# A change to a kernel

A Trainium2 kernel in raw Bass. Each change is traced through the code before it is run; then its result is given, and at the end why.

## The inputs

From the reference program:

~~~python
kernel_name = 'mk_prb_d1_jaxref_r8_938b06'
~~~

The reference program's inputs, by name, type and shape:

~~~text
L0_attn_x: float32 [16, 256, 128]
L0_attn_ln1_w: float32 [128]
L0_attn_ln1_b: float32 [128]
L0_attn_Wqk: float32 [32, 128]
L0_attn_bqk: float32 [32]
L0_attn_Wv: float32 [256, 128]
L0_attn_bv: float32 [256]
L0_attn_Wg: float32 [256, 128]
L0_attn_bg: float32 [256]
L0_attn_Wo: float32 [128, 256]
L0_attn_bo: float32 [128]
L0_attn_ln2_w: float32 [128]
L0_attn_ln2_b: float32 [128]
L0_attn_gamma: float32 [4, 32]
L0_attn_beta: float32 [4, 32]
L0_attn_pos_emb: float32 [65]
L0_ffn_W_r: float32 [128, 128]
L0_ffn_W_k: float32 [128, 128]
L0_ffn_W_v: float32 [128, 128]
L0_ffn_mu_r: float32 [128]
L0_ffn_mu_k: float32 [128]
~~~

## The kernel

This version passes the check below. Parts that the changes do not touch are left out, as marked.

~~~python
from contextlib import ExitStack
import concourse.bass as bass
from concourse import mybir
ALU = mybir.AluOpType
ACT = mybir.ActivationFunctionType
AXIS = mybir.AxisListType
F32 = mybir.dt.float32
BF16 = mybir.dt.bfloat16
F32R = mybir.dt.float32r
P = 128
SEQ = 256
D = 128
QK = 32
E = 256
EC = E // P
GROUP = 64
HG = P // GROUP
UNIT = 512
NB = UNIT // SEQ
NT = UNIT // P
NG = UNIT // GROUP
NX = 4
BLOCK = 32
HT = NT // 2
MAX_REL = 32
WARM = 13
# ... lines 27 to 34 stand in the diff
C_FLIP = C_ALL = 416
def block_kernel(nc, x, weights, vectors, rows, consts, out):
    tokens = x.shape[0] * x.shape[1]
    units = tokens // UNIT
    final = units - 1
    assert x.shape[1] == SEQ and tokens % UNIT == 0 and units >= NX
    x_units = x.rearrange("(u b) (t p) d -> u p (b t) d", b=NB, p=P)
    out_units = out.rearrange("(u b) (t p) d -> u p (b t) d", b=NB, p=P)
    ratio_rows = nc.dram_tensor("ratio_rows", (2, UNIT), F32, kind="Internal").ap()
    with ExitStack() as ctx:
        def sb(name, shape, dt=F32):
            return ctx.enter_context(nc.sbuf_tensor(name, shape, dt))
        def sem(name):
            return ctx.enter_context(nc.semaphore(name))
        w = sb("w", [P, W_ALL])
        vec = sb("vec", [P, V_ALL])
        cst = sb("cst", [P, C_ALL])
        row = sb("row", [P, R_ALL])
        bv = sb("bv", [1, E])
# ... lines 54 to 59 stand in the diff
        whi = sb("whi", [P, W_O], F32R)
        wlo = sb("wlo", [P, W_O], F32R)
        ln1b_wide = sb("ln1b_wide", [P, P])
        pbias = sb("pbias", [P, EC + 1])
        wo = sb("wo", [P, EC, D])
        wo_sum = sb("wo_sum", [P, EC])
        bo_sum = sb("bo_sum", [P, 1])
        bo = sb("bo", [P, D])
# ... lines 68 to 75 left out
        Q = [sb(f"Q{p}", [P, UNIT]) for p in range(2)]
# ... lines 77 to 79 left out
        xhi = sb("xhi", [P, UNIT], F32R)
        xlo = sb("xlo", [P, UNIT], F32R)
        xn0 = sb("xn0", [P, NT, D])
        xnT = sb("xnT", [P, NB, SEQ + 1])
        step = sb("step", [P, NB, SEQ])
        xr = sb("xr", [P, NB, SEQ])
        xk = sb("xk", [P, NB, SEQ])
        kr = sb("kr", [P, UNIT])
        kact = sb("kact", [P, UNIT])
        rt = sb("rt", [P, UNIT])
# ... lines 90 to 97 stand in the diff
        lk = sb("lk", [P, NT, QK])
        v = sb("v", [P, NT, E])
        g = [sb(f"g{p}", [P, EC, UNIT]) for p in range(2)]
        a1 = sb("a1", [P, NT, GROUP])
        a2 = sb("a2", [P, NT, P])
        kvs = sb("kvs", [3 * QK, NB, E], F32R)
        lqs = sb("lqs", [3 * QK, UNIT], F32R)
        gated = sb("gated", [P, EC, UNIT])
        squared = sb("squared", [P, D])
        power = sb("power", [P, NT])
        st2 = sb("st2", [P, NT, 6])
        mv2 = sb("mv2", [P, NT, 2])
        var3 = sb("var3", [P, NT])
        rstd3 = sb("rstd3", [P, NT])
        o1 = sb("o1", [P, NT, D])
        Y = [sb(f"Y{p}", [P, NT, D]) for p in range(2)]
        ps = ctx.enter_context(nc.psum_tensor("ps", [P, 8, 512], F32))
        ln2w, ln2b = row[:, R_LN2W:R_LN2W + D], row[:, R_LN2B:R_LN2B + D]
# ... lines 116 to 133 stand in the diff
        x_loaded = [sem(f"x_loaded{b}") for b in range(NX)]
        q_stored = sem("q_stored")
        q_loaded = [sem(f"q_loaded{p}") for p in range(2)]
        k_copied, lq_copied = sem("k_copied"), sem("lq_copied")
        y_stored = [sem(f"y_stored{p}") for p in range(2)]
        setup_pool, idle_ready, heads_built = sem("setup_pool"), sem("idle_ready"), sem("heads_built")
        ln1b_ready, wf_ready = sem("ln1b_ready"), sem("wf_ready")
        w_split, pbias_done, pbias_ready = sem("w_split"), sem("pbias_done"), sem("pbias_ready")
        row_done, row_ready = sem("row_done"), sem("row_ready")
# ... lines 143 to 151 left out
        xhi_ready, xlo_ready, xnT_ready = sem("xhi_ready"), sem("xlo_ready"), sem("xnT_ready")
        step_ready, mix_ready = sem("step_ready"), sem("mix_ready")
        qk_done, s_ready, Z_ready = sem("qk_done"), sem("s_ready"), sem("Z_ready")
        heads_done, lk_done = sem("heads_done"), sem("lk_done")
        heads_ready, lk_ready = sem("heads_ready"), sem("lk_ready")
        g_done, g_ready, v_done, v_ready = sem("g_done"), sem("g_ready"), sem("v_done"), sem("v_ready")
        scores_done, a1_ready, a2_ready = sem("scores_done"), sem("a1_ready"), sem("a2_ready")
        k_done, kr_ready, kact_ready = sem("k_done"), sem("kr_ready"), sem("kact_ready")
        r_done, rt_ready = sem("r_done"), sem("rt_ready")
        ffnv_done, ffn_ready = sem("ffnv_done"), sem("ffn_ready")
        xb_ready, rest_ready = sem("xb_ready"), sem("rest_ready")
        kv_done, kvh_ready, kv_ready = sem("kv_done"), sem("kvh_ready"), sem("kv_ready")
# ... lines 164 to 181 left out
        def _(sp):
            def load(n):
                if n >= NX:
                    sp.wait_ge(xa_ready, NT * (n - NX + 1))
                    sp.wait_ge(xb_ready, n - NX + 1)
                sp.dma_start(X[n % NX][:], x_units[n]).then_inc(x_loaded[n % NX], 16)
            def store_ratio(n):
                sp.wait_ge(qT_ready, n)
                if n >= 3:
                    sp.wait_ge(q_loaded[n % 2], 16 * ((n - 1) // 2))
                blocks = ratio_rows[n % 2].rearrange("(t b j) -> b t j", t=NT, j=BLOCK)
                for b in range(P // BLOCK):
                    sp.dma_start(blocks[b], qT[n % 2][b * BLOCK:b * BLOCK + NT, :]).then_inc(q_stored, 16)
            def spread_ratio(n):
                sp.wait_ge(q_stored, 16 * (P // BLOCK) * n)
                if n >= 3:
                    sp.wait_ge(xnT_ready, n - 1)
                sp.dma_start(Q[n % 2][:], ratio_rows[n % 2:n % 2 + 1, :].to_broadcast([P, UNIT])
                             ).then_inc(q_loaded[n % 2], 16)
            def store(n):
                sp.wait_ge(y_ready, NT * (n + 1))
                sp.dma_start(out_units[n], Y[n % 2][:]).then_inc(y_stored[n % 2], 16)
# ... lines 204 to 212 stand in the diff
            skewed = bass.AP(rows.tensor, R_POS, [[1, GROUP], [0, NG], [1, GROUP]])
            sp.dma_start(qb[GROUP:P, :].rearrange("p (c i) -> p c i", c=NG), skewed
                         ).then_inc(bias_loaded, 16)
            sp.dma_start(w[:, W_O:W_ALL], weights[:, W_O:W_ALL]).then_inc(w_rest_loaded, 16)
            load(2)
            load(3)
            store_ratio(1)
            spread_ratio(1)
            for u in range(units):
                if u:
                    store(u - 1)
                if u + 2 < units:
                    store_ratio(u + 2)
                    spread_ratio(u + 2)
                if u + NX < units:
                    load(u + NX)
            for t in range(0, NT, 2):
                store_tile(sp, t)
            for p in range(2):
                stores = (units + 1 - p) // 2 + (NT - 1 if p == final % 2 else 0)
                sp.wait_ge(y_stored[p], 16 * stores)
        @block.gpsimd
        def _(pool):
            pool.memset(ones[:], 1.0).then_inc(setup_pool, 1)
            pool.memset(mhalf[:], -0.5).then_inc(setup_pool, 1)
            pool.memset(idle[:], 1.0).then_inc(idle_ready, 1)
            for b in range(NB):
                pool.memset(xnT[:, b, 0:1], 0.0).then_inc(setup_pool, 1)
            pool.memset(a2[:], 0.0).then_inc(setup_pool, 1)
            pool.memset(kb[0:QK, :], 0.0).then_inc(setup_pool, 1)
            pool.memset(q[:], 0.0).then_inc(setup_pool, 1)
            pool.wait_ge(idle_ready, 1)
            pool.wait_ge(setup_pool, 5 + NB)
# ... lines 246 to 253 left out
            def shifts(n):
# ... lines 255 to 258 left out
                pool.tensor_tensor(shift[:], minus[n % 2][:], rstd[n % 2][:, 1, :], ALU.mult
                                   ).then_inc(shift_ready, 1)
            def half_ratios(n):
# ... lines 262 to 264 left out
                pool.tensor_tensor(q_half[:], rstd[n % 2][:, 0, :], var[n % 2][:, 1, :], ALU.mult
                                   ).then_inc(q_half_ready, 1)
            def ratios(n):
                pool.wait_ge(q_half_ready, n)
                if n >= 2:
                    pool.wait_ge(qT_ready, n - 1)
                pool.tensor_tensor(q[:, 0:NT], q_half[:], rstd[n % 2][:, 1, :], ALU.mult
                                   ).then_inc(q_ready, 1)
            def steps(n):
                pool.wait_ge(xnT_ready, n + 1)
                if n:
                    pool.wait_ge(mix_ready, 2 * n)
# ... lines 277 to 288 stand in the diff
                if n:
                    pool.wait_ge(att_done, EC * n)
                pool.tensor_tensor(lqs[QK:2 * QK, :], qb[0:QK, :], lqs[0:QK, :].bitcast(F32),
                                   ALU.subtract).then_inc(lq_ready, 1)
                pool.wait_ge(lq_ready, n + 1)
            def residuals(u):
                pool.wait_ge(row_loaded, 16)
                wait_input(pool, u)
                if u:
                    pool.wait_ge(rest_ready, u)
                pool.tensor_tensor(xb[:], X[u % NX][:], ln2b.unsqueeze(1).to_broadcast([P, NT, D]),
                                   ALU.add).then_inc(xb_ready, 1)
            def squares(u):
# ... lines 302 to 304 left out
                pool.tensor_tensor(kact[:], kr[:], kr[:], ALU.mult).then_inc(kact_ready, 1)
            def rests(u):
                pool.wait_ge(ffn_ready, u + 1)
# ... lines 308 to 312 left out
            def rstd3s(u):
                pool.wait_ge(var3_ready, u + 1)
                if u:
                    pool.wait_ge(y_ready, NT * u)
                pool.tensor_tensor(rstd3[:], var3[:], mhalf[:, 0, :], ALU.pow).then_inc(rstd3_ready, 1)
            pool.wait_ge(var_ready, 2)
            for half, ready in ((1, first_rstd_ready), (0, rstd_ready)):
                pool.tensor_tensor(rstd[0][:, half, :], var[0][:, half, :], mhalf[:, half, :], ALU.pow
# ... lines 321 to 330 stand in the diff
            steps(0)
            pool.wait_ge(mix_ready, 2)
            low_queries(0, step_ready, 1)
            for u in range(units):
                if u:
                    rstd3s(u - 1)
                    residuals(u)
                if u + 2 < units:
# ... lines 339 to 341 left out
                if u + 1 < units:
                    rotary_inputs(u + 1)
                    steps(u + 1)
                if u + 2 < units:
# ... lines 346 to 350 left out
                if u + 1 < units:
# ... lines 352 to 354 left out
            for h in range(2):
                half = slice(h * HT, (h + 1) * HT)
# ... lines 357 to 360 left out
        def _(dve):
# ... lines 362 to 368 left out
            def variances(n):
# ... lines 370 to 379 left out
                dve.tensor_scalar(var[n % 2][:, 1, :], mv[n % 2][:, :, 1], 1.0 + EPS, EPS * EPS, ALU.mult,
                                  ALU.add).then_inc(var_ready, 1)
                if n >= 2:
                    if n >= 3:
                        dve.wait_ge(shift_ready, n - 2)
                    dve.tensor_scalar(minus[n % 2][:], mv[n % 2][:, :, 0], -1.0, None, ALU.mult
                                      ).then_inc(minus_ready, 1)
            def normalize(n):
# ... lines 388 to 392 left out
                for t in range(NT):
                    dve.tensor_scalar(xa[:, t, :], X[n][:, t, :], mv[n][:, t, 0:1],
                                      rstd[n][:, 1, t:t + 1], ALU.subtract, ALU.mult).then_inc(xa_ready, 1)
            def normalize_mixed():
                dve.wait_ge(rstd_ready, 1)
                for t in range(NT):
                    dve.tensor_scalar(xn0[:, t, :], X[0][:, t, :], mv[0][:, t, 0:1],
                                      rstd[0][:, 0, t:t + 1], ALU.subtract, ALU.mult).then_inc(xn_ready, 1)
            def transposed_mixed():
                dve.wait_ge(xnT_done, 1)
                dve.wait_ge(setup_pool, 5 + NB)
                dve.tensor_copy(xnT[:, :, 1:SEQ + 1], p_r.rearrange("p (b n) -> p b n", b=NB)
                                ).then_inc(xnT_ready, 1)
# ... lines 406 to 410 left out
            def low_part(n):
# ... lines 412 to 414 left out
                dve.tensor_tensor(xlo[:], p_xa(n), xhi[:].bitcast(F32), ALU.subtract
                                  ).then_inc(xlo_ready, 1)
            def rescale(n):
# ... lines 418 to 420 left out
                dve.tensor_tensor(xnT[:, :, 1:SEQ + 1], p_xa(n).rearrange("p (b n) -> p b n", b=NB),
                                  Q[n % 2][:].rearrange("p (b n) -> p b n", b=NB), ALU.mult
                                  ).then_inc(xnT_ready, 1)
            def mix(n):
# ... lines 425 to 427 left out
                dve.scalar_tensor_tensor(out=xk[:], in0=step[:], scalar=vec[:, V_MUK:V_MUK + 1],
                                         in1=xnT[:, :, 0:SEQ], op0=ALU.mult, op1=ALU.add
# ... lines 430 to 432 left out
                dve.scalar_tensor_tensor(out=xr[:], in0=step[:], scalar=vec[:, V_MUR:V_MUR + 1],
                                         in1=xnT[:, :, 0:SEQ], op0=ALU.mult, op1=ALU.add
                                         ).then_inc(mix_ready, 1)
            def linear_keys(u):
# ... lines 437 to 439 left out
                dve.tensor_copy(lk[:].rearrange("p t d -> p (t d)"), p_lk[:, 0:NT * QK]
                                ).then_inc(lk_ready, 1)
            def low_kv(u):
                for b in range(NB):
                    dve.wait_ge(kvh_ready, NB * u + b + 1)
                    dve.scalar_tensor_tensor(out=kvs[2 * QK:3 * QK, b, :],
                                             in0=p_kv[2 * b * QK:(2 * b + 1) * QK, 0:E],
                                             scalar=1.0 / SEQ, in1=kvs[0:QK, b, :].bitcast(F32),
                                             op0=ALU.mult, op1=ALU.subtract).then_inc(kv_ready, 1)
            def gate(u):
                dve.wait_ge(g_ready, EC * (u + 1))
                if u:
                    dve.wait_ge(o_done, u)
                for c in range(EC):
                    dve.wait_ge(att_done, EC * u + c + 1)
                    dve.tensor_tensor(gated[:, c, :], p_att[:, c, :], g[u % 2][:, c, :], ALU.mult
                                      ).then_inc(gated_ready, 1)
            def feed_forward(u):
                dve.wait_ge(rt_ready, u + 1)
# ... lines 459 to 461 left out
                dve.scalar_tensor_tensor(out=ffn[:], in0=rt[:], scalar=1.0, in1=p_ffn,
                                         op0=ALU.add, op1=ALU.mult).then_inc(ffn_ready, 1)
            def out_norm(u):
                dve.wait_ge(o_done, u + 1)
                for t in range(NT):
                    dve.bn_stats(st2[:, t, :], p_o[:, t * D:(t + 1) * D]).then_inc(stats3_ready, 1)
# ... lines 468 to 474 left out
                dve.tensor_tensor(o1[:], p_o.rearrange("p (t d) -> p t d", t=NT),
                                  ln2w.unsqueeze(1).to_broadcast([P, NT, D]), ALU.mult
                                  ).then_inc(o1_ready, 1)
            def normalized(u, t):
                dve.scalar_tensor_tensor(out=Y[u % 2][:, t, :], in0=o1[:, t, :],
                                         scalar=rstd3[:, t:t + 1], in1=rest[:, t * D:(t + 1) * D],
                                         op0=ALU.mult, op1=ALU.add).then_inc(y_ready, 1)
# ... lines 482 to 489 left out
            def split_weights():
                dve.wait_ge(w_split, 1)
                dve.scalar_tensor_tensor(out=wlo[:], in0=w[:, 0:W_O], scalar=vec[:, V_LN1W:V_LN1W + 1],
                                         in1=whi[:].bitcast(F32), op0=ALU.mult, op1=ALU.subtract
                                         ).then_inc(w_split, 1)
            def wide_columns():
                dve.wait_ge(idle_ready, 1)
                dve.wait_ge(vec_loaded, 16)
                dve.tensor_scalar(ln1b_wide[:], idle[:], 0.0, vec[:, V_LN1B:V_LN1B + 1], ALU.mult, ALU.add
                                  ).then_inc(ln1b_ready, 1)
            def column_biases():
                dve.wait_ge(pbias_done, 1)
                dve.tensor_tensor(pbias[:], vec[:, V_BG:V_BG + EC + 1], p_column,
                                  ALU.add).then_inc(pbias_ready, 1)
            def output_means():
                dve.wait_ge(w_rest_loaded, 16)
                dve.tensor_reduce(wo_sum[:], w[:, W_O:W_O + EC * D].rearrange("p (c d) -> p c d", c=EC),
                                  AXIS.X, ALU.add).then_inc(sums_ready, 1)
                dve.wait_ge(row_loaded, 16)
                dve.tensor_reduce(bo_sum[:], row[:, R_BO:R_BO + D], AXIS.X, ALU.add).then_inc(sums_ready, 1)
                dve.wait_ge(sums_ready, 2)
                dve.tensor_scalar(wo_sum[:], wo_sum[:], -1.0 / D, None, ALU.mult).then_inc(means_ready, 1)
                dve.tensor_scalar(bo_sum[:], bo_sum[:], -1.0 / D, None, ALU.mult).then_inc(means_ready, 1)
            stats(0)
            variances(0)
            wide_columns()
            normalize(0)
            split_weights()
            column_biases()
# ... lines 519 to 529 stand in the diff
            transposed_mixed()
            stats(2)
            mix(0)
            for u in range(units):
                if u == 0:
                    linear_keys(0)
                    low_part(1)
                    variances(2)
# ... lines 538 to 540 left out
                else:
                    if u + 2 < units:
# ... lines 543 to 546 left out
                    if u + 1 < units:
# ... lines 548 to 551 left out
                if u + 1 < units:
                    gate(u)
                    if u + 2 < units:
# ... lines 555 to 558 left out
            dve.wait_ge(g_ready, EC * (u + 1))
            dve.wait_ge(o_done, u)
            dve.wait_ge(att_done, EC * (u + 1))
            for b in range(NB):
                at = slice(b * SEQ, (b + 1) * SEQ)
                for c in range(EC):
                    dve.tensor_tensor(gated[:, c, at], p_att[:, c, at], g[u % 2][:, c, at], ALU.mult
                                      ).then_inc(gated_ready, 1)
            feed_forward(u)
            for h in range(2):
                half = slice(h * HT, (h + 1) * HT)
# ... lines 570 to 572 left out
                dve.tensor_scalar(var3[:, half], power[:, half], 1.0 / D, EPS, ALU.mult, ALU.add
                                  ).then_inc(var3_ready, 1)
                dve.tensor_tensor(o1[:, half, :],
                                  p_last[h][:, h * HT * D:(h + 1) * HT * D].rearrange("p (t d) -> p t d", t=HT),
                                  ln2w.unsqueeze(1).to_broadcast([P, HT, D]), ALU.mult).then_inc(o1_ready, 1)
# ... lines 578 to 586 left out
        def _(act):
            def normalize(n):
                act.wait_ge(shift_ready, n - 1)
                act.wait_ge(xaT_done, n)
                for t in range(NT):
                    act.activation(xa[:, t, :], X[n % NX][:, t, :], ACT.Identity,
                                   bias=shift[:, t:t + 1], scale=rstd[n % 2][:, 1, t:t + 1]
                                   ).then_inc(xa_ready, 1)
            def high_part(n):
                act.wait_ge(xaT_done, n + 1)
                if n:
                    act.wait_ge(v_done, 2 * n)
                act.activation(xhi[:], p_xa(n), ACT.Identity).then_inc(xhi_ready, 1)
            def silu_qk(n):
# ... lines 601 to 626 stand in the diff
                              ).then_inc(lq_copied, 16)
            def silu_gate(n):
                for c in range(EC):
                    act.wait_ge(g_done, EC * n + c + 1)
                    if n >= 2:
                        act.wait_ge(gated_ready, EC * (n - 1))
                    act.activation(g[n % 2][:, c, :], p_g[:, c, :], ACT.Silu, bias=pbias[:, c:c + 1]
                                   ).then_inc(g_ready, 1)
                    if n and c == 0:
                        copy_queries(n)
            def value_biases(n):
                for h in range(2):
                    if n:
                        act.wait_ge(gated_ready, EC * (n - 1) + h + 1)
                    act.activation(p_v[:, h, :].rearrange("p (t e) -> p t e", t=2),
                                   row[:, R_BV:R_BV + E].unsqueeze(1).to_broadcast([P, 2, E]),
                                   ACT.Identity).then_inc(vbias_ready, 1)
            def silu_values(u):
                for h in range(2):
                    act.wait_ge(v_done, 2 * u + h + 1)
                    if u:
                        act.wait_ge(att_done, EC * u)
                    act.activation(v[:, 2 * h:2 * h + 2, :].rearrange("p t e -> p (t e)"),
                                   p_v[:, h, :], ACT.Silu).then_inc(v_ready, 1)
# ... lines 651 to 654 left out
            def scores_square(u):
                act.wait_ge(a1_ready, u + 1)
                if u:
                    act.wait_ge(att_done, EC * u)
                else:
                    act.wait_ge(setup_pool, 5 + NB)
                for h in range(HG):
                    at = slice(h * GROUP, (h + 1) * GROUP)
                    act.activation(a2[at, :, at], a1[at, :, :], ACT.Square).then_inc(a2_ready, 1)
# ... lines 664 to 668 left out
            def sigmoid(u):
                act.wait_ge(r_done, u + 1)
                if u:
                    act.wait_ge(ffn_ready, u)
                act.activation(rt[:], p_r, ACT.Tanh, scale=0.5).then_inc(rt_ready, 1)
            def high_kv(u):
                act.wait_ge(kv_done, u + 1)
                if u:
                    act.wait_ge(att_done, EC * u)
                for b in range(NB):
                    act.activation(kvs[0:2 * QK, b, :], p_kv[2 * b * QK:2 * (b + 1) * QK, 0:E],
                                   ACT.Identity, scale=1.0 / SEQ).then_inc(kvh_ready, 1)
            def centre_output():
                act.wait_ge(w_rest_loaded, 16)
                act.activation(wf[:], w[:, W_F:W_F + D], ACT.Identity, scale=0.5).then_inc(wf_ready, 1)
                act.wait_ge(means_ready, 2)
                for c in range(EC):
                    act.activation(wo[:, c, :], w[:, W_O + c * D:W_O + (c + 1) * D], ACT.Identity,
                                   bias=wo_sum[:, c:c + 1]).then_inc(wo_ready, 1)
                act.activation(bo[:], row[:, R_BO:R_BO + D], ACT.Identity, bias=bo_sum[:, 0:1]
                               ).then_inc(wo_ready, 1)
            def output_bias(u, banks):
                act.wait_ge(wo_ready, EC + 1)
# ... lines 692 to 694 left out
                for h, bank in enumerate(banks):
                    if bank is p_k:
                        act.wait_ge(kr_ready, u + 1)
                    act.activation(bank[:, h * share * D:(h + 1) * share * D].rearrange(
                                       "p (t d) -> p t d", t=share),
                                   bo[:].unsqueeze(1).to_broadcast([P, share, D]),
                                   ACT.Identity).then_inc(obias_ready, 1)
            act.dma_start(X[0][:, HT:NT, :], x_units[0][:, HT:NT, :]).then_inc(first_loaded[1], 16)
            act.dma_start(vec[:], vectors).then_inc(vec_loaded, 16)
            act.dma_start(ident, consts[:, C_ID:C_ID + P]).then_inc(ident_loaded, 16)
            act.dma_start(bv[:], rows[R_BV:R_BV + E].unsqueeze(0)).then_inc(bv_loaded, 16)
            act.wait_ge(setup_pool, 2)
            act.activation(table[:], mhalf[:, 0, 0:1], ACT.Silu)
            act.dma_start(cst[:, C_ROPE:C_ALL], consts[:, C_ROPE:C_ALL]).then_inc(cst_loaded, 16)
            act.dma_start(row[:, R_BO:R_ALL], rows[R_BO:R_ALL].unsqueeze(0).to_broadcast([P, R_ALL - R_BO])
                          ).then_inc(row_loaded, 16)
            act.wait_ge(vec_loaded, 16)
            act.wait_ge(w_loaded, 16)
            act.activation(whi[:], w[:, 0:W_O], ACT.Identity, scale=vec[:, V_LN1W:V_LN1W + 1]
                           ).then_inc(w_split, 1)
            act.wait_ge(row_done, 1)
            act.activation(row[:, R_BV:R_BV + E], p_row, ACT.Identity).then_inc(row_ready, 1)
            high_part(0)
            act.wait_ge(row_ready, 1)
# ... lines 719 to 723 left out
            for u in range(units):
                silu_values(u)
                if u == 0:
                    copy_queries(0)
                scores_relu(u)
                if u + 1 < units:
                    high_part(u + 1)
                scores_square(u)
                keys_relu(u)
                sigmoid(u)
# ... lines 734 to 739 stand in the diff
                    normalize(u + 2)
                output_bias(u, [p_o] if u < final else p_last)
                if u + 1 < units:
                    move_heads(u + 1)
                    silu_gate(u + 1)
                    value_biases(u + 1)
            for t in range(NT):
                h = t // HT
                if t % HT == 0:
                    act.wait_ge(o_done, units + h)
                if t:
                    act.wait_ge(power_ready, t)
                act.activation(squared[:], p_last[h][:, t * D:(t + 1) * D], ACT.Square,
                               accum_out=power[:, t:t + 1]).then_inc(power_ready, 1)
            for t in range(1, NT, 2):
                store_tile(act, t)
        @block.tensor
        def _(pe):
            def tile(t):
                return slice(t * P, (t + 1) * P)
            def warm_up():
                pe.wait_ge(idle_ready, 1)
                for i in range(WARM):
                    pe.matmul(ps[:, (0, 1, 6)[i % 3], :], idle[:],
                              idle[:].unsqueeze(1).to_broadcast([P, NT, P]), start=True, stop=True)
            def column_products():
# ... lines 766 to 774 stand in the diff
                pe.wait_ge(bv_loaded, 16)
                pe.wait_ge(setup_pool, 5 + NB)
                pe.matmul(p_row, ln1b_wide[:], w[:, W_V:W_V + E], start=True, stop=False)
                pe.matmul(p_row, ones[:], bv[:], start=False, stop=True).then_inc(row_done, 1)
            def transposes_mixed():
                pe.wait_ge(xlo_ready, 1)
                for t in range(NT):
                    pe.wait_ge(xn_ready, t + 1)
                    last = pe.transpose(p_r[:, tile(t)], xn0[:, t, :], ident)
                last.then_inc(xnT_done, 1)
            def transposes(n):
                if n:
                    pe.wait_ge(g_ready, EC * n - 1)
                for t in range(NT):
# ... lines 789 to 822 stand in the diff
                    pe.wait_ge(vbias_ready, 2 * n + h + 1)
                    for t in range(2):
                        at = tile(2 * h + t)
                        dst = p_v[:, h, t * E:(t + 1) * E]
                        pe.matmul(dst, xhi[:, at], whi[:, wv], start=False, stop=False, skip_group_check=True)
                        pe.matmul(dst, xhi[:, at], wlo[:, wv], start=False, stop=False, skip_group_check=True)
                        last = pe.matmul(dst, xlo[:, at], whi[:, wv], start=False, stop=True,
                                         skip_group_check=True)
                    last.then_inc(v_done, 1)
            def scores(u):
                if u == 0:
# ... lines 834 to 842 stand in the diff
                        at = slice(t * P + h * GROUP, t * P + (h + 1) * GROUP)
                        last = pe.matmul(p_scores[h * GROUP:(h + 1) * GROUP, t * GROUP:(t + 1) * GROUP],
# ... lines 845 to 851 stand in the diff
                last.then_inc(lk_done, 1)
            def mix_keys(u):
                pe.wait_ge(w_rest_loaded, 16)
                pe.wait_ge(g_ready, EC * (u + 1))
                pe.wait_ge(mix_ready, 2 * u + 1)
# ... lines 857 to 866 stand in the diff
                                     w[:, W_R:W_R + D], start=True, stop=True)
# ... lines 868 to 874 stand in the diff
                            last = pe.matmul(p_kv[r * QK:(r + 1) * QK, 0:E], lk[:, 2 * b + t, :],
                                             v[:, 2 * b + t, :], start=(t == 0), stop=(t == 1))
                last.then_inc(kv_done, 1)
            def quadratic(u):
                pe.wait_ge(a2_ready, HG * (u + 1))
                for c in range(EC):
                    for t in range(NT):
                        pe.matmul(p_att[:, c, tile(t)], v[:, t, c * P:(c + 1) * P], a2[:, t, :],
                                  start=(t == 0), stop=False, skip_group_check=True)
            def linear(u):
                pe.wait_ge(lq_ready, u + 1)
                pe.wait_ge(lq_copied, 16 * (u + 1))
                pe.wait_ge(kv_ready, NB * (u + 1))
                for c in range(EC):
                    for b in range(NB):
                        last = pe.matmul(p_att[:, c, b * SEQ:(b + 1) * SEQ], kvs[:, b, c * P:(c + 1) * P],
                                         lqs[:, b * SEQ:(b + 1) * SEQ], start=False, stop=True,
                                         skip_group_check=True)
                    last.then_inc(att_done, 1)
            def mix_values(u):
                pe.wait_ge(wf_ready, 1)
                pe.wait_ge(rt_ready, u + 1)
                pe.wait_ge(kact_ready, u + 1)
                for t in range(NT):
                    last = pe.matmul(p_ffn[:, tile(t)], kact[:, tile(t)], wf[:], start=True, stop=True)
                last.then_inc(ffnv_done, 1)
            def project_output(u, banks):
                pe.wait_ge(wo_ready, EC + 1)
                share = NT // len(banks)
                for h, bank in enumerate(banks):
                    pe.wait_ge(obias_ready, u + h + 1)
                    pe.wait_ge(gated_ready, EC * (u + 1 + h))
                    for t in range(h * share, (h + 1) * share):
                        for c in range(EC):
                            last = pe.matmul(bank[:, tile(t)], gated[:, c, tile(t)], wo[:, c, :],
                                             start=False, stop=(c == EC - 1), skip_group_check=True)
                    last.then_inc(o_done, 1)
            warm_up()
            column_products()
            row_product()
            pe.wait_ge(ident_loaded, 16)
            transposes(0)
# ... lines 917 to 922 stand in the diff
            for u in range(units):
                scores(u)
                linear_keys(u)
                if u + 1 < units:
                    transposes(u + 1)
                mix_keys(u)
                receptance(u)
                if u + 1 < units:
# ... lines 931 to 934 left out
                if u + 1 < units:
# ... lines 936 to 938 left out
                project_output(u, [p_o] if u < final else p_last)
                if u + 1 < units:
                    project_values(u + 1)
def constants():
    import numpy as np
    half = QK // 2
    c = np.zeros((P, C_FLIP + GROUP), np.float32)
    c[:, C_ID:C_ID + P] = np.eye(P)
    inv = np.float32(10000.0) ** (-np.arange(half, dtype=np.float32) / np.float32(half))
    angle = np.arange(SEQ, dtype=np.float32)[None, :] * inv.astype(np.float32)[:, None]
    cos, sin = np.cos(angle.astype(np.float64)), np.sin(angle.astype(np.float64))
    table = np.concatenate([cos, cos, -sin, sin])
    c[:, C_ROPE:C_ROPE + SEQ] = np.concatenate([table, table])
    c[:, C_HEADEYE:C_HEADEYE + QK] = np.tile(np.eye(QK), (4, 1))
    c[0:GROUP, C_FLIP:C_FLIP + GROUP] = GROUP * np.eye(GROUP)[::-1]
    return c
def kernel(L0_attn_x, L0_attn_ln1_w, L0_attn_ln1_b, L0_attn_Wqk, L0_attn_bqk, L0_attn_Wv, L0_attn_bv,
           L0_attn_Wg, L0_attn_bg, L0_attn_Wo, L0_attn_bo, L0_attn_ln2_w, L0_attn_ln2_b, L0_attn_gamma,
           L0_attn_beta, L0_attn_pos_emb, L0_ffn_W_r, L0_ffn_W_k, L0_ffn_W_v, L0_ffn_mu_r, L0_ffn_mu_k):
    import numpy as np
    import concourse.bacc as bacc
    from concourse.bass_utils import run_bass_kernel_spmd
    x = np.ascontiguousarray(L0_attn_x)
    half = QK // 2
    swap = np.r_[half:QK, 0:half]
    wo = np.asarray(L0_attn_Wo).T
    weights = np.concatenate(
        [L0_attn_Wqk.T, np.asarray(L0_attn_Wqk)[swap].T, L0_attn_Wv.T, L0_attn_Wg.T, wo[:P], wo[P:],
         L0_ffn_W_r.T, L0_ffn_W_k.T, L0_ffn_W_v.T], axis=1)
    vectors = np.zeros((P, V_ALL), np.float32)
    vectors[:, V_LN1W] = L0_attn_ln1_w
    vectors[:, V_LN1B] = L0_attn_ln1_b
    vectors[:, V_MUR] = L0_ffn_mu_r
# ... lines 972 to 980 stand in the diff
        "x": x, "weights": np.ascontiguousarray(weights), "vectors": vectors,
        "rows": np.concatenate([L0_attn_bv, L0_attn_bo, L0_attn_ln2_w, L0_attn_ln2_b, reach]),
        "consts": constants(),
    }
    nc = bacc.Bacc("TRN2", target_bir_lowering=False, num_devices=1)
    args = {name: nc.dram_tensor(f"in_{name}", a.shape, mybir.dt.from_np(a.dtype),
                                 kind="ExternalInput").ap() for name, a in ins.items()}
    out = nc.dram_tensor("out_y", x.shape, F32, kind="ExternalOutput").ap()
# ... lines 989 to 991 left out
~~~

## The check

Each version is built for the chip and then run in the instruction-level simulator with its race detector on. The run must end, and the outputs must be finite and agree with the reference within bounds. A version can fail by a data race, a semaphore race, a deadlock, NaN or inf, wrong values, a read of memory that it has not written, or a refusal by the build. The simulator fills memory that was never written with NaN and refuses most reads of bytes that still belong to an earlier tile. The race detector takes semaphore waits and drains, with what follows from them, as order. Queue order serves between TensorE's matmuls and transposes, except in the row-tile case below; on another engine it does not order a compute instruction's write after an earlier compute instruction's read, whatever the distance. It also counts as data races, when nothing orders them, two engines on one PSUM bank and 32-partition quadrant, reads included; two matmuls from different row tiles of one tiling mode into one bank and quadrant; and two Pool instructions in which different Q7 cores both read or both write the same 16 partitions, the cores being counted from each operand's start partition. A wait on an engine's compute instruction covers its earlier compute instructions. Most reads of SBUF or PSUM bytes last written under another tensor's name are refused, padding included.

## Change 1, to the kernel above

~~~diff
--- before.py
+++ after.py
@@ -27,8 +27,8 @@
 EPS = 1e-5
 W_QK, W_V, W_G, W_O, W_R, W_K, W_F = 0, 64, 320, 576, 832, 960, 1088
 W_ALL = 1216
-V_LN1W, V_LN1B, V_MUR, V_MUK, V_BG, V_BQK, V_HEADS = 0, 1, 2, 3, 4, 6, 7
-V_ALL = 11
+V_LN1W, V_LN1B, V_MUR, V_MUK, V_BG, V_BQK, V_HEADS, V_BETAS = 0, 1, 2, 3, 4, 6, 7, 11
+V_ALL = 15
 R_BV, R_BO, R_LN2W, R_LN2B = 0, 256, 384, 512
 R_POS = R_ALL = 640
 C_ID, C_ROPE, C_HEADEYE = 0, 128, 384
@@ -54,6 +54,8 @@
         ones = sb("ones", [1, P])
         idle = sb("idle", [P, P], BF16)
         heads = sb("heads", [P, 4 * QK])
+        betas = sb("betas", [P, 4 * QK])
+        offsets = sb("offsets", [P, SEQ])
         mhalf = sb("mhalf", [P, 2, NT])
         table = sb("table", [P, 1])
         wf = sb("wf", [P, D])
@@ -90,8 +92,8 @@
         ffn = sb("ffn", [P, UNIT])
         xb = sb("xb", [P, NT, D])
         rest = sb("rest", [P, UNIT])
-        s = sb("s", [2 * QK, UNIT])
-        Z = sb("Z", [P, NB, SEQ])
+        s = sb("s", [P, SEQ])
+        Z = sb("Z", [P, SEQ])
         qb = sb("qb", [P, UNIT])
         kb = sb("kb", [P, UNIT])
         kl = sb("kl", [P, UNIT])
@@ -116,18 +118,22 @@
         ident = cst[:, C_ID:C_ID + P]
         rope = cst[:, C_ROPE:C_ROPE + SEQ]
         p_att = p_v = ps[:, 0:2, :]
-        p_lk = p_kv = p_heads = ps[:, 2, :]
+        p_heads = ps[:, 2:8:5, 0:SEQ]
         p_g = ps[:, 3:5, :]
         p_k = ps[:, 4, :]
-        p_r = p_ffn = ps[:, 5, :]
+        p_lk = p_r = p_kv = p_ffn = ps[:, 5, :]
         p_o = ps[:, 6, :]
         p_scores = p_qk = ps[:, 7, :]
-        p_column, p_row = ps[:, 7, 0:EC + 1], ps[:, 2, E:2 * E]
+        p_column, p_row = ps[:, 7, 0:EC + 1], ps[:, 3, 0:E]
         p_last = [p_o, p_k]
+        def by_sequence(rows):
+            return rows.rearrange("p (b n) -> p b n", b=NB)
         def p_xa(n):
             return ps[:, 5 if n == 0 else 3, :]
         w_loaded, vec_loaded, cst_loaded = sem("w_loaded"), sem("vec_loaded"), sem("cst_loaded")
-        row_loaded, w_rest_loaded, rope_loaded = sem("row_loaded"), sem("w_rest_loaded"), sem("rope_loaded")
+        row_loaded, w_rest_loaded = sem("row_loaded"), sem("w_rest_loaded")
+        betas_built, offsets_done = sem("betas_built"), sem("offsets_done")
+        offsets_ready, seeds_ready = sem("offsets_ready"), sem("seeds_ready")
         flip_loaded, bias_loaded = sem("flip_loaded"), sem("bias_loaded")
         ident_loaded, bv_loaded = sem("ident_loaded"), sem("bv_loaded")
         first_loaded = [sem(f"first_loaded{h}") for h in range(2)]
@@ -204,9 +210,6 @@
             sp.dma_start(X[0][:, 0:HT, :], x_units[0][:, 0:HT, :]).then_inc(first_loaded[0], 16)
             sp.dma_start(w[:, 0:W_O], weights[:, 0:W_O]).then_inc(w_loaded, 16)
             load(1)
-            lower = consts[2 * QK:P, C_ROPE:C_ROPE + SEQ]
-            sp.dma_start(Z[2 * QK:P, :, :], lower.unsqueeze(1).to_broadcast([P - 2 * QK, NB, SEQ])
-                         ).then_inc(rope_loaded, 16)
             flip = consts[0:GROUP, C_FLIP:C_FLIP + GROUP]
             sp.dma_start(kb[GROUP:P, :].rearrange("p (c j) -> p c j", c=NG),
                          flip.unsqueeze(1).to_broadcast([GROUP, NG, GROUP])).then_inc(flip_loaded, 16)
@@ -277,12 +280,10 @@
                 pool.tensor_tensor(step[:], xnT[:, :, 1:SEQ + 1], xnT[:, :, 0:SEQ],
                                    ALU.subtract).then_inc(step_ready, 1)
             def rotary_inputs(n):
-                pool.wait_ge(s_ready, n + 1)
+                pool.wait_ge(s_ready, NB * (n + 1))
                 if n:
                     pool.wait_ge(heads_done, n)
-                pool.tensor_tensor(Z[0:2 * QK, :, :], s[:].rearrange("p (b n) -> p b n", b=NB),
-                                   rope[0:2 * QK, :].unsqueeze(1).to_broadcast([2 * QK, NB, SEQ]),
-                                   ALU.mult).then_inc(Z_ready, 1)
+                pool.tensor_tensor(Z[:], s[:], rope, ALU.mult).then_inc(Z_ready, 1)
             def low_queries(n, before, count):
                 pool.wait_ge(before, count)
                 pool.wait_ge(heads_ready, 3 * (n + 1))
@@ -321,10 +322,11 @@
                                    ).then_inc(ready, 1)
             pool.wait_ge(cst_loaded, 16)
             pool.wait_ge(vec_loaded, 16)
-            for h in range(4):
-                pool.tensor_scalar(heads[:, h * QK:(h + 1) * QK], cst[:, C_HEADEYE:C_HEADEYE + QK],
-                                   vec[:, V_HEADS + h:V_HEADS + h + 1], None, ALU.mult
-                                   ).then_inc(heads_built, 1)
+            eye = cst[:, C_HEADEYE:C_HEADEYE + QK].unsqueeze(1).to_broadcast([P, 4, QK])
+            for tile, at, built in ((betas, V_BETAS, betas_built), (heads, V_HEADS, heads_built)):
+                pool.tensor_tensor(tile[:].rearrange("p (h j) -> p h j", h=4), eye,
+                                   vec[:, at:at + 4].unsqueeze(2).to_broadcast([P, 4, QK]), ALU.mult
+                                   ).then_inc(built, 1)
             rstds(1)
             half_ratios(1)
             ratios(1)
@@ -519,11 +521,11 @@
             stats(1)
             low_part(0)
             variances(1)
-            dve.wait_ge(s_ready, 1)
+            dve.wait_ge(offsets_done, 1)
+            dve.tensor_copy(offsets[:], p_heads[:, 0, :]).then_inc(offsets_ready, 1)
+            dve.wait_ge(s_ready, NB)
             dve.wait_ge(cst_loaded, 16)
-            dve.tensor_tensor(Z[0:2 * QK, :, :], s[:].rearrange("p (b n) -> p b n", b=NB),
-                              rope[0:2 * QK, :].unsqueeze(1).to_broadcast([2 * QK, NB, SEQ]),
-                              ALU.mult).then_inc(Z_ready, 1)
+            dve.tensor_tensor(Z[:], s[:], rope, ALU.mult).then_inc(Z_ready, 1)
             normalize_mixed()
             flip_ratios(1)
             normalize(1)
@@ -601,26 +603,40 @@
                 act.wait_ge(qk_done, n + 1)
                 if n:
                     act.wait_ge(Z_ready, n)
-                act.activation(s[:], p_qk[0:2 * QK, :], ACT.Silu, bias=pbias[0:2 * QK, EC:EC + 1]
-                               ).then_inc(s_ready, 1)
+                for b in range(NB):
+                    at = slice(b * 2 * QK, (b + 1) * 2 * QK)
+                    act.activation(s[at, :], p_qk[at, b * SEQ:(b + 1) * SEQ], ACT.Silu,
+                                   bias=pbias[at, EC:EC + 1]).then_inc(s_ready, 1)
+            def head_offsets(n):
+                act.wait_ge(s_ready, NB * (n + 1))
+                act.wait_ge(offsets_ready, 1)
+                act.activation(p_heads, offsets[:].unsqueeze(1).to_broadcast([P, NB, SEQ]), ACT.Identity
+                               ).then_inc(seeds_ready, 1)
             def first_heads():
                 act.wait_ge(heads_done, 1)
-                act.activation(kb[QK:2 * QK, :], p_heads[2 * QK:3 * QK, :], ACT.Identity).then_inc(k_copied, 16)
-                act.activation(qb[0:2 * QK, :], p_heads[0:2 * QK, :], ACT.Identity).then_inc(heads_ready, 1)
-                act.activation(kl[2 * QK:P, :], p_heads[2 * QK:P, :], ACT.Identity).then_inc(heads_ready, 1)
-                act.activation(lqs[0:QK, :], p_heads[0:QK, :], ACT.Identity).then_inc(heads_ready, 1)
+                act.activation(by_sequence(kb[QK:2 * QK, :]), p_heads[2 * QK:3 * QK, :, :],
+                               ACT.Identity).then_inc(k_copied, 16)
+                act.activation(by_sequence(qb[0:2 * QK, :]), p_heads[0:2 * QK, :, :],
+                               ACT.Identity).then_inc(heads_ready, 1)
+                act.activation(by_sequence(kl[2 * QK:P, :]), p_heads[2 * QK:P, :, :],
+                               ACT.Identity).then_inc(heads_ready, 1)
+                act.activation(by_sequence(lqs[0:QK, :]), p_heads[0:QK, :, :],
+                               ACT.Identity).then_inc(heads_ready, 1)
             def move_heads(n):
                 act.wait_ge(heads_done, n + 1)
                 act.wait_ge(lk_done, n)
                 act.wait_ge(k_copied, 16 * n)
-                act.activation(kl[2 * QK:P, :], p_heads[2 * QK:P, :], ACT.Identity).then_inc(heads_ready, 1)
+                act.activation(by_sequence(kl[2 * QK:P, :]), p_heads[2 * QK:P, :, :],
+                               ACT.Identity).then_inc(heads_ready, 1)
                 act.wait_ge(lq_ready, n)
                 act.wait_ge(scores_done, n)
-                act.activation(qb[0:2 * QK, :], p_heads[0:2 * QK, :], ACT.Identity).then_inc(heads_ready, 1)
+                act.activation(by_sequence(qb[0:2 * QK, :]), p_heads[0:2 * QK, :, :],
+                               ACT.Identity).then_inc(heads_ready, 1)
                 act.wait_ge(heads_ready, 3 * n + 1)
                 act.dma_start(kb[QK:2 * QK, :], kl[2 * QK:3 * QK, :]).then_inc(k_copied, 16)
                 act.wait_ge(att_done, EC * n)
-                act.activation(lqs[0:QK, :], p_heads[0:QK, :], ACT.Identity).then_inc(heads_ready, 1)
+                act.activation(by_sequence(lqs[0:QK, :]), p_heads[0:QK, :, :],
+                               ACT.Identity).then_inc(heads_ready, 1)
             def copy_queries(n):
                 act.wait_ge(heads_ready, 3 * (n + 1))
                 act.dma_start(lqs[2 * QK:3 * QK, :].bitcast(F32), lqs[0:QK, :].bitcast(F32)
@@ -734,6 +750,8 @@
                 if u + 1 < units:
                     silu_qk(u + 1)
                 high_kv(u)
+                if u + 1 < units:
+                    head_offsets(u + 1)
                 if u == 0:
                     centre_output()
                 if u + 2 < units:
@@ -766,9 +784,11 @@
                 pe.wait_ge(vec_loaded, 16)
                 pe.wait_ge(w_loaded, 16)
                 b = vec[:, V_LN1B:V_LN1B + 1]
-                for c in range(EC + 1):
-                    at = W_G + c * P if c < EC else W_QK
-                    last = pe.matmul(p_column[:, c:c + 1], w[:, at:at + P], b, start=True, stop=True)
+                for c in range(EC):
+                    at = W_G + c * P
+                    pe.matmul(p_column[:, c:c + 1], w[:, at:at + P], b, start=True, stop=True)
+                qk = w[:, W_QK:W_QK + 2 * QK].unsqueeze(1).to_broadcast([P, NB, 2 * QK])
+                last = pe.matmul(p_column[:, EC:EC + 1], qk, b, start=True, stop=True)
                 last.then_inc(pbias_done, 1)
             def row_product():
                 pe.wait_ge(ln1b_ready, 1)
@@ -789,34 +809,48 @@
                     pe.wait_ge(xa_ready, NT * n + t + 1)
                     last = pe.transpose(p_xa(n)[:, tile(t)], xa[:, t, :], ident)
                 last.then_inc(xaT_done, 1)
-            def project(n, dst, at):
-                pe.matmul(dst, whi[:, at:at + P], xhi[:], start=True, stop=False)
-                pe.matmul(dst, wlo[:, at:at + P], xhi[:], start=False, stop=False)
+            def project(n, dst, high, low):
+                pe.matmul(dst, high, xhi[:], start=True, stop=False)
+                pe.matmul(dst, low, xhi[:], start=False, stop=False)
                 pe.wait_ge(xlo_ready, n + 1)
-                return pe.matmul(dst, whi[:, at:at + P], xlo[:], start=False, stop=True)
+                return pe.matmul(dst, high, xlo[:], start=False, stop=True)
             def project_qk(n):
                 pe.wait_ge(xhi_ready, n + 1)
                 if n:
                     pe.wait_ge(a1_ready, n)
                 else:
                     pe.wait_ge(pbias_ready, 1)
-                project(n, p_qk, W_QK).then_inc(qk_done, 1)
+                high, low = (part[:, W_QK:W_QK + 2 * QK].unsqueeze(1).to_broadcast([P, NB, 2 * QK])
+                             for part in (whi, wlo))
+                project(n, p_qk, high, low).then_inc(qk_done, 1)
             def project_gate(n):
                 if n:
                     pe.wait_ge(xnT_ready, n + 1)
                     pe.wait_ge(kr_ready, n)
+                else:
+                    pe.wait_ge(row_ready, 1)
                 for c in range(EC):
-                    project(n, p_g[:, c, :], W_G + c * P).then_inc(g_done, 1)
+                    at = slice(W_G + c * P, W_G + (c + 1) * P)
+                    project(n, p_g[:, c, :], whi[:, at], wlo[:, at]).then_inc(g_done, 1)
+            def rotated_offsets():
+                pe.wait_ge(betas_built, 1)
+                pe.wait_ge(s_ready, NB)
+                for b in range(NB):
+                    at = slice(b * 2 * QK, (b + 1) * 2 * QK)
+                    last = pe.matmul(p_heads[:, b, :], betas[at, :], rope[at, :], start=True, stop=True)
+                last.then_inc(offsets_done, 1)
             def rotary_heads(n):
                 if n:
-                    pe.wait_ge(kv_ready, NB * n)
+                    pe.wait_ge(seeds_ready, n)
                 else:
-                    pe.wait_ge(heads_built, 4)
-                    pe.wait_ge(rope_loaded, 16)
-                    pe.wait_ge(row_ready, 1)
+                    pe.wait_ge(heads_built, 1)
+                    pe.wait_ge(offsets_ready, 1)
                 pe.wait_ge(Z_ready, n + 1)
-                pe.matmul(p_heads, heads[:], Z[:].rearrange("p b n -> p (b n)"), start=True, stop=True
-                          ).then_inc(heads_done, 1)
+                for b in range(NB):
+                    at = slice(b * 2 * QK, (b + 1) * 2 * QK)
+                    last = pe.matmul(p_heads[:, b, :], heads[at, :], Z[at, :], start=False, stop=True,
+                                     skip_group_check=True)
+                last.then_inc(heads_done, 1)
             def project_values(n):
                 wv = slice(W_V, W_V + E)
                 for h in range(2):
@@ -834,9 +868,7 @@
                     pe.wait_ge(flip_loaded, 16)
                     pe.wait_ge(bias_loaded, 16)
                     pe.wait_ge(setup_pool, 5 + NB)
-                    pe.wait_ge(heads_ready, 1)
-                else:
-                    pe.wait_ge(heads_ready, 3 * u + 2)
+                pe.wait_ge(heads_ready, 3 * (u + 1))
                 pe.wait_ge(k_copied, 16 * (u + 1))
                 for t in range(NT):
                     for h in range(HG):
@@ -845,7 +877,10 @@
                                          kb[:, at], qb[:, at], start=True, stop=True)
                 last.then_inc(scores_done, 1)
             def linear_keys(u):
-                pe.wait_ge(heads_ready, 3 * (u + 1))
+                if u:
+                    pe.wait_ge(ffn_ready, u)
+                else:
+                    pe.wait_ge(xnT_ready, 1)
                 for t in range(NT):
                     last = pe.transpose(p_lk[:, t * QK:(t + 1) * QK], kl[3 * QK:P, tile(t)],
                                         cst[3 * QK:P, C_ID + 3 * QK:C_ID + P])
@@ -857,10 +892,7 @@
                 pe.matmul(p_k, w[:, W_K:W_K + D], xk[:].rearrange("p b n -> p (b n)"),
                           start=True, stop=True).then_inc(k_done, 1)
             def receptance(u):
-                if u:
-                    pe.wait_ge(ffn_ready, u)
-                else:
-                    pe.wait_ge(xnT_ready, 1)
+                pe.wait_ge(lk_ready, u + 1)
                 pe.wait_ge(mix_ready, 2 * (u + 1))
                 for t in range(NT):
                     last = pe.matmul(p_r[:, tile(t)], xr[:].rearrange("p b n -> p (b n)")[:, tile(t)],
@@ -868,7 +900,7 @@
                 last.then_inc(r_done, 1)
             def keys_by_values(u):
                 pe.wait_ge(v_ready, 2 * (u + 1))
-                pe.wait_ge(lk_ready, u + 1)
+                pe.wait_ge(rt_ready, u + 1)
                 for t in range(2):
                     for b in range(NB):
                         for r in (2 * b, 2 * b + 1):
@@ -917,6 +949,7 @@
             pe.wait_ge(w_split, 2)
             project_qk(0)
             project_gate(0)
+            rotated_offsets()
             rotary_heads(0)
             transposes_mixed()
             project_values(0)
@@ -972,9 +1005,12 @@
     vectors[:, V_MUK] = L0_ffn_mu_k
     vectors[:, V_BG:V_BG + EC] = np.asarray(L0_attn_bg).reshape(EC, P).T
     bqk, gamma, beta = np.asarray(L0_attn_bqk), np.asarray(L0_attn_gamma), np.asarray(L0_attn_beta)
-    vectors[0:2 * QK, V_BQK] = np.concatenate([bqk, bqk[swap]])
-    heads = np.concatenate([gamma.T, gamma.T[swap], beta.T, beta.T[swap]])
-    vectors[:, V_HEADS:V_HEADS + 4] = heads[:, [1, 0, 2, 3]]
+    order = [1, 0, 2, 3]
+    for b in range(NB):
+        at = slice(b * 2 * QK, (b + 1) * 2 * QK)
+        vectors[at, V_BQK] = np.concatenate([bqk, bqk[swap]])
+        vectors[at, V_HEADS:V_HEADS + 4] = np.concatenate([gamma.T, gamma.T[swap]])[:, order]
+        vectors[at, V_BETAS:V_BETAS + 4] = np.concatenate([beta.T, beta.T[swap]])[:, order]
     away = np.minimum(np.abs(np.arange(P) - (GROUP - 1)), MAX_REL)
     reach = np.asarray(L0_attn_pos_emb)[away]
     ins = {
~~~

### Trace

1. Hunks in order.
- Constants: `V_BETAS` = 11, `V_ALL` = 15.
- SBUF: adds `betas` and `offsets`; `s` and `Z` become [128, 256].
- PSUM map: `p_heads` is `ps[:, 2:8:5, 0:SEQ]`, banks 2 and 7; `p_lk` and `p_kv` move to bank 5; `p_row` moves to bank 3. Adds `betas_built`, `offsets_done`, `offsets_ready`, `seeds_ready`; drops `rope_loaded`.
- SP: the load of Z's lower half goes.
- Pool: `rotary_inputs` counts s_ready by NB; the head build becomes two products.
- DVE: copies the offsets out of bank 2, then builds Z.
- ACT: silu in two halves, new `head_offsets`, head moves through 3-D views.
- - PE: duplicated QK columns, `rotated_offsets`, accumulating `rotary_heads`, changed waits in `project_gate`, `scores`, `linear_keys`, `receptance`, `keys_by_values`.
- Host: vectors duplicated per 64 rows.

2. Space. `s` falls from 2048 to 1024 bytes, Z from 2048 to 1024. `betas` adds 512, `offsets` 1024, `vec` 16. The net is -496 bytes.

3. Does the QK projection give what silu reads? The stationary operand is [128, 2, 64] with step 0 on the middle dimension: 128 columns, output partitions 0-63 and 64-127 equal. Partitions come from dim 0 and later dims are element steps, so the pattern is encodable. Silu with b=0 reads partitions 0-63, columns 0-255; b=1 reads 64-127, columns 256-511. The bias is `pbias[at, EC:EC + 1]`: `p_column` column 2 is now duplicated the same way, and `vectors[at, V_BQK]` is filled for both halves (V_BG + 2 = 6 = V_BQK). Values agree.

4. Is the head arithmetic unchanged? Formerly Z rows 64-127 were rope itself and the weights there were beta. Now `betas[at]` times `rope[at]` gives that part, and `heads[at]` times `Z[at]` the gamma part. Rope is `np.concatenate([table, table])`, 64 rows twice, so rows 64-127 serve sequence 1. HEADEYE repeats every 32 rows, and the column order is still [1, 0, 2, 3]. The Pool product [128, 4, 32] broadcasts `vec[:, at:at+4]` along j, matching the old four scalar products. The offsets do not depend on b, so copying `p_heads[:, 0, :]` serves both sequences.

5. Do written bits let `start=False` add? At n=0 `rotated_offsets` writes columns 0-255 of banks 2 and 7 with start=True, setting their bits; the heads matmuls then add. At n=1, bank 7: `project_qk(1)` starts and sets all 512 columns in four quadrants; silu reads, ACT writes the seed without touching bits, and the matmul adds onto it. Bank 2: after unit 0 no other printed target names it (warm_up uses 0, 1, 6; p_row uses 3; lk and kv use 5), so its bits stay set. The same holds at the last unit. In bank 7 `scores` clears and partly resets bits, but the next `project_qk` runs before the next seed. A non-zero seed is safe only where bits are set, and they are.

6. Row tiles. b=0 uses rows 0-63 into bank 2; b=1 uses rows 64-127 into bank 7. The two tiles never share a bank. The increment sits on b=1, while DVE reads b=0's bank; matmuls complete in program order, and a wait on an instruction covers earlier ones.

7. Bank 7 in time at startup. DVE reads p_column; `pbias_ready` guards `project_qk(0)`. ACT silu reads; `rotated_offsets` waits `s_ready` NB = 2. DVE copies bank 2; `rotary_heads(0)` waits `offsets_ready`. ACT moves heads; `scores(0)` now waits heads_ready 3 and k_copied 16, so all four reads are over before bank 7 is overwritten. The old bound of 1 would have been short; 3(u+1) closes it, and at u=1 the bound is 6.

8. Seed writes. `head_offsets(1)` writes banks 2 and 7 on ACT. Earlier readers of bank 2 are DVE's copy of the offsets, covered by `act.wait_ge(offsets_ready, 1)`, and ACT's own head moves. Queue order alone would not do, but `act.wait_ge(s_ready, NB * (n + 1))` waits on a later ACT instruction and covers them. The matmuls of unit 0 were seen through heads_done. Bank 7's QK matmul was seen through qk_done. `rotary_heads(1)` waits seeds_ready 1; at n the count is n. The offsets tile is written once, before `offsets_ready`.

9. Startup inputs and cycle. Rope on PE: Pool waits cst_loaded before betas, and PE waits betas_built 1; DVE waits cst_loaded itself. DVE now stops on offsets_done, which needs project_gate(0): row_ready from ACT, and xlo_ready from `low_part(0)`, earlier on DVE. Betas need var_ready 2, cst and vec, nothing after the DVE stop. s_ready needs ACT's silu after qk_done. No cycle appears in the printed part.

10. Bank 3. `row_product` writes it, ACT copies it and raises row_ready, and `project_gate(0)` waits row_ready 1 before its start=True. p_xa(1) comes later on PE.

11. Bank 5, unit 0. `transposes_mixed` output is read by DVE, xnT_ready 1; `linear_keys(0)` waits that. Its kl operand is covered by `scores(0)` having waited heads_ready 3 on the same queue. DVE copies lk; `receptance(0)` waits lk_ready 1. ACT takes tanh; `keys_by_values(0)` waits rt_ready 1, and its lk operand follows from receptance's wait. For u=1 and later, `linear_keys(u)` waits ffn_ready u, the last bank 5 reader of unit u-1.

12. What guards kv reads from `mix_values`, now in the same bank? Its own waits are wf, rt and kact, none of which covers low_kv or, after unit 0, high_kv. `linear(u)` waits `kv_ready, NB * (u + 1)`, and low_kv follows kvh_ready, so PE order linear before mix_values closes it. The calls are left out. The seven missing calls fit the gaps of four and three lines; definition order puts linear first, but the printed lines do not prove it.

13. Removing kv_ready from rotary_heads: bank 2 no longer holds kv, so nothing there needs it. For deadlock, seeds_ready follows high_kv(u), which needs kv_done; since rotary_heads(u+1) formerly waited kv_ready NB*(u+1), it must stand after keys_by_values(u). ACT's `move_heads` comes later and needs heads_done only then. Its last part waits att_done, while scores(u+1) is in the next PE trip, so the stronger wait closes no loop.

14. Receptance now waits on DVE's linear keys. At u=0 that is first in the DVE loop. For later u the DVE placement is left out; a cycle would need linear_keys(u) behind a DVE call that needs receptance(u) or later PE work, such as low_kv(u), gate(u), feed_forward(u) or mix(u+1), which nothing printed suggests.

15. WAR on the small tiles. silu(n) waits Z_ready n, releasing s; Pool waits heads_done n before rewriting Z. Z_ready's first increment is DVE's, and Pool's follows heads_done 1, so they are ordered. No printed line still names rope_loaded.

16. Weighing: no fault is established. The riskiest new access is the ACT seed written into banks 2 and 7 and added to with start=False; `pe.wait_ge(seeds_ready, n)` and the bits set by `project_qk` and `rotated_offsets` close it. What remains open is mix_values against the kv reads in bank 5, resting on unseen call order, and builder acceptance of the step-0 stationary view. The forecast is a pass.

Verdict before the run: it passes the check (chance of passing: 80 in 100).

### Result

The version was refused by the build.

~~~text
AssertionError: matmul: the stationary operand (lhsT) lowers to [[1216, 128], [0, 2], [1, 64]], which must be a [K, M] pattern with exactly one free dimension (got 3 dims including the partition dim); slice or rearrange lhsT so its free dims merge (the compiler back end: "RHS AP can only have one free dimension")
  line 1025, in kernel: block_kernel(nc, out=out, **args)
  line 774, in block_kernel: @block.tensor
  line 945, in _: column_products()
  line 791, in column_products: last = pe.matmul(p_column[:, EC:EC + 1], qk, b, start=True, stop=True)
~~~

## Trying a fix

The message rejects the stationary operand of the third matmul in `column_products`. Its pattern [[1216, 128], [0, 2], [1, 64]] is `w` with row pitch `W_ALL` = 1216 over 128 partitions, NB = 2 repeats at step 0, and 2 * QK = 64 columns. Step 0 cannot merge with step 1, so two free dimensions remain where one is allowed. The change introduced this broadcast. It repeats it over `whi` and `wlo` in `project_qk`, which would be refused next. A repair must supply 128 contiguous columns holding the 64 twice. Widening the QK block in `weights` does so for `w`, `whi` and `wlo` at once. Single full-width products also keep all 512 columns of bank 7 written in every quadrant, which the seeded accumulation needs.

~~~diff
--- before.py
+++ after.py
@@ -26,6 +26,6 @@
 WARM = 13
 EPS = 1e-5
-W_QK, W_V, W_G, W_O, W_R, W_K, W_F = 0, 64, 320, 576, 832, 960, 1088
-W_ALL = 1216
+W_QK, W_V, W_G, W_O, W_R, W_K, W_F = 0, 128, 384, 640, 896, 1024, 1152
+W_ALL = 1280
 V_LN1W, V_LN1B, V_MUR, V_MUK, V_BG, V_BQK, V_HEADS, V_BETAS = 0, 1, 2, 3, 4, 6, 7, 11
 V_ALL = 15
@@ -788,5 +788,5 @@
                     at = W_G + c * P
                     pe.matmul(p_column[:, c:c + 1], w[:, at:at + P], b, start=True, stop=True)
-                qk = w[:, W_QK:W_QK + 2 * QK].unsqueeze(1).to_broadcast([P, NB, 2 * QK])
+                qk = w[:, W_QK:W_QK + P]
                 last = pe.matmul(p_column[:, EC:EC + 1], qk, b, start=True, stop=True)
                 last.then_inc(pbias_done, 1)
@@ -821,6 +821,5 @@
                 else:
                     pe.wait_ge(pbias_ready, 1)
-                high, low = (part[:, W_QK:W_QK + 2 * QK].unsqueeze(1).to_broadcast([P, NB, 2 * QK])
-                             for part in (whi, wlo))
+                high, low = (part[:, W_QK:W_QK + P] for part in (whi, wlo))
                 project(n, p_qk, high, low).then_inc(qk_done, 1)
             def project_gate(n):
@@ -997,5 +996,6 @@
     wo = np.asarray(L0_attn_Wo).T
     weights = np.concatenate(
-        [L0_attn_Wqk.T, np.asarray(L0_attn_Wqk)[swap].T, L0_attn_Wv.T, L0_attn_Wg.T, wo[:P], wo[P:],
+        [L0_attn_Wqk.T, np.asarray(L0_attn_Wqk)[swap].T, L0_attn_Wqk.T, np.asarray(L0_attn_Wqk)[swap].T,
+         L0_attn_Wv.T, L0_attn_Wg.T, wo[:P], wo[P:],
          L0_ffn_W_r.T, L0_ffn_W_k.T, L0_ffn_W_v.T], axis=1)
     vectors = np.zeros((P, V_ALL), np.float32)
~~~

All three stationary slices now have one free dimension of 128. Each later weight offset rises by 64, matching the 64 extra host columns, and `W_ALL` becomes 1280. The tensors `w`, `whi` and `wlo` grow by 256 bytes per partition each, 768 together, small beside SBUF. The remaining risk is a fault the refusal hid: the strided `p_heads` view, the seeded accumulation, or the left-out call order in bank 5. A pass is more likely than not. Chance of passing: 80 in 100.

The patched version passed the check.

The run confirms that the patched version, not run on a chip, builds and passes. The patch cures the fault for the check. The refused build stopped before `project_qk`, whose two stationary operands have the same form and break the same rule. The seeded accumulation does not need "all 512 columns" of bank 7: `ps[:, 2:8:5, 0:SEQ]` uses 256 in each of its two banks. The 768 added bytes give up the change's saving of 496. The "must" in "A repair must supply 128 contiguous columns" is too strong for `column_products`: there two products with 64 stationary columns each, written to partitions 0-63 and 64-127, are another possible mend, untried.

## Why change 1 failed

The rule that decides the case comes from the builder: a matmul's stationary operand is a [K, M] pattern with exactly one free dimension. Two free dimensions merge only when the outer step equals the inner step times the inner count, here 1 times 64, and the broadcast has step 0. Before the change `w[:, at:at + P]` and `whi[:, at:at + P]` were plain slices of P real columns, with one free dimension each.

On a chip. The build refuses this version, so no program exists and nothing reaches a chip.

The trace in hindsight. Step 3 went wrong. It said "Partitions come from dim 0 and later dims are element steps, so the pattern is encodable." That applied the general operand rule and took it as enough for a matmul's stationary side. Whether that side takes a second free dimension was never asked. The printed code gave a warning: the broadcast in `warm_up`, `idle[:].unsqueeze(1).to_broadcast([P, NT, P])`, stands on the moving side, while its stationary operand is plain `idle[:]`. Every stationary operand printed before the change has one free dimension, so the change brought in a new form with no precedent.

Step 16 did leave "builder acceptance of the step-0 stationary view" open, yet ranked the PSUM seed as the riskiest access and forecast a pass. Step 3 had already treated the view as settled. The patched version keeps the seed and passes.

To carry over. When a change gives a matmul a broadcast or multi-dimensional stationary operand, write out its [step, count] list and check that the free dimensions merge into one. A view of the same shape accepted on the moving side proves nothing for lhsT.
